# A change to a kernel

A Trainium2 kernel in raw Bass. Each change is traced through the code before it is run; then its result is given, and at the end why.

## The inputs

From the reference program:

~~~python
kernel_name = 'mk_adj_ffn_d1_adj_r2_d27da9'
~~~

The reference program's inputs, by name, type and shape:

~~~text
x: float32 [64, 128, 256]
adj: int32 [128, 128]
L0_gnn_W: float32 [256, 128]
L0_gnn_a: float32 [2, 128, 1]
L0_ffn_gate_w: float32 [16, 256]
L0_ffn_expert_bias: float32 [16]
L0_ffn_shared_gate_up: float32 [512, 256]
L0_ffn_shared_down: float32 [256, 256]
L0_ffn_expert_gate_up: float32 [16, 512, 256]
L0_ffn_expert_down: float32 [16, 256, 256]
~~~

## The kernel

This version passes the check below. Parts that the changes do not touch are left out, as marked.

~~~python
from contextlib import ExitStack
import concourse.bass as bass
from concourse import mybir
ALU = mybir.AluOpType
ACT = mybir.ActivationFunctionType
AX_X = mybir.AxisListType.X
F32 = mybir.dt.float32
F32R = mybir.dt.float32r
BF16 = mybir.dt.bfloat16
I32 = mybir.dt.int32
U32 = mybir.dt.uint32
P = 128
TILES = 64
TOKENS = TILES * P
D = 256
KD = D // P
O = 128
FF = 256
KF = FF // P
E = 16
TOP = 3
EPS = 1e-5
SLOPE = 0.2
NEG = -1e9
GS = 4
GROUPS = TILES // GS
REGION = TOKENS + P
TAG, GATE = D, D + E
ROW = D + 2 * E
LIST_ROWS = E * REGION + P
NO_ROW = 4 * TOKENS * TOP
SLOTS = (TOKENS * TOP + E * (P - 1)) // P
SLOTS += -SLOTS % 4
WIDE = 2 * FF
WX = KD * WIDE + KF * D
RING = 4
C_ID, C_LOW = 0, P
C_IOTA = 2 * P
C_BASE = C_IOTA + E
C_TAG = C_BASE + E
C_TILE = C_TAG + GS
C_PAD = C_TILE + 2
C_ONE = C_PAD + ROW
C_MOVE = C_ONE + E
C_ALL = C_MOVE + E
LN1_STEPS, ATT_STEPS, X1_STEPS, ROUTE_STEPS, POS_STEPS = 7, 3, 9, 13, 4
GROUP_SCATTERS = GS * TOP
# ... lines 48 to 62 left out
def build(nc, x, adj, w, wt, at, gate_wt, bias, weights, consts, out):
    with ExitStack() as ctx:
        def sb(name, shape, dt):
            return ctx.enter_context(nc.sbuf_tensor(name, shape, dt))
        def sem(name):
            return ctx.enter_context(nc.semaphore(name))
        def wait(eng, s, value):
            if not (isinstance(value, int) and value <= 0):
                eng.wait_ge(s, value)
        def wait_alone(eng, s, value):
            value = value if isinstance(value, int) else eng.to_reg(value)
            eng.wait_ge(s_const, 16 * CONSTS)
            eng.wait_ge(s, value)
        lists = nc.dram_tensor("lists", [LIST_ROWS, ROW], F32).ap()
        split_w = nc.dram_tensor("split_w", [E, P, 2, WX], F32).ap()
        routed = nc.dram_tensor("routed", [TOKENS * TOP, D], F32).ap()
        routed_t = routed.rearrange("(t p k) d -> t p (k d)", p=P, k=TOP)
        X1 = sb("X1", [P, TILES, D], F32)
        ln2 = sb("ln2", [P, TILES, 2], F32)
        cs = sb("cs", [P, C_ALL], F32)
        ident = cs[:, C_ID:C_ID + P]
        ring = sb("ring", [P, RING, 2, WX], F32R)
        shared = sb("shared", [P, 2, WX], F32R)
        table = sb("table", [1, 4, 2 * P], I32)
        counts_i = sb("counts_i", [1, E], I32)
# ... lines 88 to 129 left out
        before = sb("before", [P, 2, E], BF16)
# ... lines 131 to 155 left out
        bank = [ctx.enter_context(nc.psum_tensor(f"bank{i}", [P, 512], F32)) for i in range(8)]
# ... lines 157 to 186 left out
        s_x2 = sem("x2_ready")
        s_t2 = sem("x2_transposed")
        s_x2T = sem("x2T_ready")
        s_lg = sem("logits")
        s_ez = sem("exp_logits")
        s_rt = sem("route_steps")
        s_rk = sem("ranks")
        s_pos = sem("position_steps")
        s_scat = [sem(f"scattered{i}") for i in range(2)]
        s_cnt = sem("counts")
        s_tb = sem("table_steps")
        s_rows = sem("table_rows")
        s_pad = [sem(f"padded{i}") for i in range(2)]
        s_xl = [sem(f"list_tile_loaded{i}") for i in range(4)]
        s_w = sem("expert_weights_loaded")
        s_xsh = sem("shared_tile_ready")
        s_tx = sem("tile_transposed")
        s_xh = sem("tile_high")
        s_xlo = sem("tile_low")
        s_gu = sem("gate_up")
        s_sg = sem("gate_ready")
        s_hid = sem("hidden_ready")
        s_th = sem("hidden_transposed")
        s_hh = sem("hidden_high")
        s_hl = sem("hidden_low")
        s_dn = sem("down")
        s_y = sem("result_ready")
        s_dest = sem("dest_ready")
        s_ys = [sem(f"result_scattered{i}") for i in range(4)]
        s_yl = [sem(f"routed_loaded{i}") for i in range(4)]
        s_acc = sem("routed_added")
        s_fin = sem("tile_finished")
        s_store = sem("stored")
        CONSTS = 7
        xg = x.rearrange("(g j) p d -> g p j d", j=GS)
        def each_group(eng, body):
            for n in range(-4, 2):
                body(n, n % 2, n // 2)
            with eng.Fori(1, (GROUPS - 4) // 2) as i:
                body(2 * i, 0, i)
                body(2 * i + 1, 1, i)
            for n in range(GROUPS - 4, GROUPS):
                body(n, n % 2, n // 2)
        def ahead(n, p, r, lag):
            if isinstance(n, int) and not 0 <= n + lag < GROUPS:
                return None
            return n + lag, (p + lag) % 2, r + (p + lag) // 2
        def stages(eng, *parts):
            def step(n, p, r):
                for lag, part in parts:
                    g = ahead(n, p, r, lag)
                    if g is not None:
                        part(*g)
            each_group(eng, step)
        def each_tile(eng, body):
            total = SLOTS + TILES
            for j in range(0, 8):
                body(j, j % 4, j // 4, True)
            with eng.Fori(2, SLOTS // 4 - 1) as i:
                for u in range(4):
                    body(4 * i + u, u, i, True)
            for j in range(SLOTS - 4, SLOTS + 4):
                body(j, j % 4, j // 4, j < SLOTS)
            with eng.Fori(SLOTS // 4 + 1, total // 4 - 1) as i:
                for u in range(4):
                    body(4 * i + u, u, i, False)
            for j in range(total - 4, total + 1):
                body(j, j % 4, j // 4, False)
        def kind(j, in_b, lag):
            if not isinstance(j, int):
                return "list" if in_b else "shared"
            return "list" if 0 <= j + lag < SLOTS else "shared" if SLOTS <= j + lag < SLOTS + TILES else None
        block = ctx.enter_context(nc.Block())
        @block.sync
        def _(sp):
            for dst, src in ((cs[:], consts), (wts[:], wt), (ats[:], at), (gws[:], gate_wt), (bias_s[:], bias),
                             (adj_i[:], adj), (wext[:, :, 0:O], w)):
                sp.dma_start(dst, src).then_inc(s_const, 16)
            def load_x(c, p, r):
                wait(sp, s_x[p], 16 * r)
                sp.dma_start(X1[:, bass.ds(4 * c, 4), :], xg[bass.ds(c, 1)].squeeze(0)).then_inc(s_x[p], 16)
            def load_weights(m):
                wait(sp, s_wlo, m)
                sp.dma_start(wst[:], weights[bass.ds(m, 1)].squeeze(0)).then_inc(s_win, 16)
            def store_weights(e, p, r):
                sp.wait_ge(s_whi, e + 2)
                sp.wait_ge(s_wlo, e + 2)
                sp.dma_start(split_w[bass.ds(e, 1)].squeeze(0), ring[:, p].bitcast(F32)).then_inc(s_wout[p], 16)
            for c in range(4):
                load_x(c, c % 2, c // 2)
            load_weights(0)
            with sp.Fori(2, GROUPS // 2) as i:
                for p in range(2):
                    load_x(2 * i + p, p, i)
            def expert_weights(n, p, r):
                load_weights(n + 1)
                store_weights(n, p, r)
            stages(sp, (0, expert_weights))
            sp.wait_ge(s_rows, 1)
            pad = cs[:, C_PAD:C_PAD + ROW]
            sp.dma_start(lists[E * REGION:E * REGION + P, :], pad).then_inc(s_pad[0], 16)
            for e in range(0, E, 2):
                c = sp.value_load(counts_i[0:1, e:e + 1], min_val=0, max_val=TOKENS)
                sp.dma_start(lists[bass.ds(c + e * REGION, P), :], pad).then_inc(s_pad[0], 16)
            sp.wait_ge(s_wout[0], 16 * (E // 2))
            sp.wait_ge(s_wout[1], 16 * (E // 2))
            for e in range(RING - 1):
                wait(sp, s_w, 16 * e)
                sp.dma_start(ring[:, e].bitcast(F32), split_w[e]).then_inc(s_w, 16)
            sp.wait_ge(s_scat[0], 16 * GROUP_SCATTERS * (GROUPS // 2))
            sp.wait_ge(s_scat[1], 16 * GROUP_SCATTERS * (GROUPS // 2))
            sp.wait_ge(s_pad[0], 16 * (E // 2 + 1))
            sp.wait_ge(s_pad[1], 16 * (E // 2))
            first_row = sp.alloc_register("first_row")
            def load_tile(j, u):
                sp.reg_load(first_row, table[0:1, 1, bass.ds(j, 1)])
                row = sp.snap(first_row, min_val=0, max_val=E * REGION)
                wait(sp, s_tx, j - 3)
                wait(sp, s_dest, j - 3)
                sp.dma_start(xs[u][:], lists[bass.ds(row, P), :]).then_inc(s_xl[u], 16)
            def next_expert(j):
                first = sp.value_load(table[0:1, 2, bass.ds(j, 1)], min_val=0, max_val=1)
                with sp.If(first == 1):
                    e = sp.value_load(table[0:1, 0, bass.ds(j, 1)], min_val=0, max_val=E - RING)
                    sp.wait_ge(s_dn, j)
                    sp.wait_ge(s_w, 16 * (e + RING - 1))
                    sp.dma_start(ring[:, bass.ds((e + RING - 1) % RING, 1)].squeeze(1).bitcast(F32),
                                 split_w[bass.ds(e + RING - 1, 1)].squeeze(0)).then_inc(s_w, 16)
                with sp.Else():
                    pass
            for j in range(3):
                load_tile(j, j)
            def step_b(j, u, r, in_b):
                ahead = 3
                if isinstance(j, int) and j == 0:
                    sp.wait_ge(s_w, 16 * (RING - 1))
                    sp.dma_start(ring[:, RING - 1].bitcast(F32), split_w[RING - 1]).then_inc(s_w, 16)
                elif kind(j, in_b, 0) == "list":
                    next_expert(j)
                if kind(j, in_b, ahead) == "list":
                    load_tile(j + ahead, (u + ahead) % 4)
                if kind(j, in_b, 0) == "shared":
                    if isinstance(j, int) and j == SLOTS:
                        for i in range(4):
                            sp.wait_ge(s_ys[i], 16 * (SLOTS // 4))
                    wait(sp, s_fin, 2 * (j - SLOTS - 3) - 1)
                    sp.dma_start(yr[:, u], routed_t[bass.ds(j - SLOTS, 1)].squeeze(0)).then_inc(s_yl[u], 16)
                if kind(j, in_b, -4) == "shared":
                    sp.wait_ge(s_fin, 2 * (j - SLOTS - 3))
                    sp.dma_start(out[bass.ds(j - SLOTS - 4, 1)].squeeze(0),
                                 X1[:, bass.ds(j - SLOTS - 4, 1)].squeeze(1)).then_inc(s_store, 16)
            each_tile(sp, step_b)
            for t in range(TILES - 3, TILES):
                sp.wait_ge(s_fin, 2 * t + 2)
                sp.dma_start(out[t], X1[:, t]).then_inc(s_store, 16)
            sp.wait_ge(s_store, 16 * TILES)
        @block.gpsimd
        def _(pool):
            def scatter(a, p, r):
                wait_alone(pool, s_pos, POS_STEPS * a + POS_STEPS)
                for j in range(GS):
                    for k in range(TOP):
                        i = TOP * j + k
                        nc.gpsimd.indirect_dma_start(
                            out=lists, out_offset=bass.IndirectOffsetOnAxis(ap=pos[p][:, i:i + 1], axis=0),
                            in_=x2[p][:, j, :], in_offset=None).then_inc(s_scat[p], 16)
            stages(pool, (0, scatter))
            def take_dest(j, u, r):
                wait_alone(pool, s_xl[u], 16 * r + 16)
                wait(pool, s_ys[u], 16 * r)
                e = pool.value_load(table[0:1, 0, bass.ds(j, 1)], min_val=0, max_val=E - 1)
                nc.gpsimd.tensor_copy(dest[u][:], xs[u][:, bass.ds(e + TAG, 1)])
                nc.gpsimd.tensor_copy(gate_j[u][:], xs[u][:, bass.ds(e + GATE, 1)]).then_inc(s_dest, 1)
            def scatter_y(j, u):
                wait_alone(pool, s_y, j + 1)
                pool.wait_ge(s_dest, j + 1)
                nc.gpsimd.indirect_dma_start(
                    out=routed, out_offset=bass.IndirectOffsetOnAxis(ap=dest[u][:, 0:1], axis=0),
                    in_=ysb[u][:], in_offset=None, bounds_check=TOKENS * TOP - 1,
                    oob_is_err=False).then_inc(s_ys[u], 16)
            def add_routed(t, u, r0):
                pool.wait_ge(s_yl[u], 16 * r0 + 16)
                for k in range(1, TOP):
                    if k > 1:
                        pool.wait_ge(s_acc, (TOP - 1) * t + k - 1)
                    nc.gpsimd.tensor_tensor(yr[:, u, 0:D], yr[:, u, 0:D], yr[:, u, k * D:(k + 1) * D],
                                            ALU.add).then_inc(s_acc, 1)
            pool.wait_ge(s_rows, 1)
            take_dest(0, 0, 0)
            def step_b(j, u, r, in_b):
                if kind(j, in_b, -1) == "list":
                    scatter_y(j - 1, (u - 1) % 4)
                if kind(j, in_b, 1) == "list":
                    take_dest(j + 1, (u + 1) % 4, r + (u + 1) // 4)
                if kind(j, in_b, 0) == "shared":
                    add_routed(j - SLOTS, u, r - SLOTS // 4)
            each_tile(pool, step_b)
        @block.scalar
        def _(act):
            nc.scalar.preload_act_table_set("natural_log_exp_and_others")
            act.wait_ge(s_const, 16 * CONSTS)
            def split_high(m, p, r):
                act.wait_ge(s_win, 16 * m + 16)
                if isinstance(m, int) and m == 0:
                    nc.scalar.activation(shared[:, 0], wst[:], ACT.Copy).then_inc(s_whi, 1)
                    return
                wait(act, s_wout[p], 16 * r)
                nc.scalar.activation(ring[:, p, 0], wst[:], ACT.Copy).then_inc(s_whi, 1)
            def guess(steps, ln_steps, count, nw, g):
                act.wait_ge(ln_steps, count)
                nc.scalar.activation(nw[:, 1], nw[:, 0], ACT.Ln).then_inc(steps, 1)
                act.wait_ge(steps, 2 * g + 1)
                nc.scalar.activation(nw[:, 2], nw[:, 1], ACT.Exp, scale=-0.5).then_inc(steps, 1)
            def guess1(g, p, r):
                guess(s_ex1, s_ln1, LN1_STEPS * g + 3, nw1, g)
            def guess2(b, p, r):
                guess(s_ex2, s_x1, X1_STEPS * b + 5, nw2, b)
            def exp_logits(a, p, r):
                act.wait_ge(s_lg, a + 1)
                wait(act, s_rt, ROUTE_STEPS * (a - 1) + 1)
                nc.scalar.activation(ez[:].rearrange("p j e -> p (j e)"), p_lg, ACT.Exp, scale=-1.0).then_inc(s_ez, 1)
            def slope(b, p, r):
                act.wait_ge(s_nb, b + 1)
                nc.scalar.activation(att[:].rearrange("p j n -> p (j n)"), p_n[:], ACT.Copy, scale=SLOPE).then_inc(s_slope, 1)
            def exp_scores(b, p, r):
                act.wait_ge(s_att, ATT_STEPS * b + ATT_STEPS)
                wait(act, s_tp, b)
                for j in range(GS):
                    last = nc.scalar.activation(prob[:, j], att[:, j], ACT.Exp, bias=nmax[:, j:j + 1],
                                                accum_out=psums[:, j:j + 1])
                last.then_inc(s_exp, 1)
            def norm1(c, p, r):
                act.wait_ge(s_ln1, LN1_STEPS * c + LN1_STEPS)
                wait(act, s_t1, c - 1)
                for j in range(GS):
                    last = nc.scalar.activation(xn1[:, p, j], X1[:, bass.ds(4 * c + j, 1)].squeeze(1), ACT.Identity,
                                                bias=ln1[:, p, j, 1:2], scale=ln1[:, p, j, 0:1])
                last.then_inc(s_xn1, 1)
            def copy_probT(b, p, r):
                act.wait_ge(s_tp, b + 1)
                wait(act, s_out, b)
                nc.scalar.activation(probT[:].rearrange("p j e -> p (j e)"), p_pt[:], ACT.Copy).then_inc(s_pT, 1)
            def copy_xnT(c, p, r):
                act.wait_ge(s_t1, c + 1)
                wait(act, s_h, c)
                nc.scalar.activation(xnT[:, 0], p_t[0][:], ACT.Copy)
                nc.scalar.activation(xnT[:, 1], p_t[1][:], ACT.Copy).then_inc(s_xnT, 1)
            def copy_h(c, p, r):
                act.wait_ge(s_h, c + 1)
                wait(act, s_out, c - 1)
                wait(act, s_x1, X1_STEPS * (c - 2) + 2)
                for i in range(2):
                    last = nc.scalar.activation(hsb[:, p, 2 * i:2 * i + 2],
                                                p_h[i][:, 0:2 * (O + 2)].rearrange("p (j n) -> p j n", j=2), ACT.Copy)
                last.then_inc(s_hsb, 1)
            def norm2(b, p, r):
                act.wait_ge(s_x1, X1_STEPS * b + X1_STEPS)
                wait(act, s_scat[p], 16 * GROUP_SCATTERS * r)
                for j in range(GS):
                    t = 4 * b + j
                    last = nc.scalar.activation(x2[p][:, j, 0:D], X1[:, bass.ds(t, 1)].squeeze(1), ACT.Identity,
                                                bias=ln2[:, bass.ds(t, 1), 1], scale=ln2[:, bass.ds(t, 1), 0])
                last.then_inc(s_x2, 1)
            def copy_x2T(b, p, r):
                act.wait_ge(s_t2, b + 1)
                wait(act, s_lg, b)
                nc.scalar.activation(x2T[:, 0], p_t[0][:], ACT.Copy)
                nc.scalar.activation(x2T[:, 1], p_t[1][:], ACT.Copy).then_inc(s_x2T, 1)
            def split_next(n, p, r):
                split_high(n + 1, p, r)
            split_high(0, 0, 0)
            stages(act, (2, slope), (3, norm1), (1, guess2), (3, copy_xnT), (2, exp_scores), (3, copy_h), (2, copy_probT),
                   (1, norm2), (1, copy_x2T), (4, guess1), (0, split_next), (1, exp_logits))
            act.wait_ge(s_rows, 1)
            for e in range(1, E, 2):
                c = act.value_load(counts_i[0:1, e:e + 1], min_val=0, max_val=TOKENS)
                act.dma_start(lists[bass.ds(c + e * REGION, P), :], cs[:, C_PAD:C_PAD + ROW]).then_inc(s_pad[1], 16)
            def tile_high(j, u):
                act.wait_ge(s_tx, j + 1)
                nc.scalar.activation(xTh[:, u % 2].rearrange("p k t -> p (k t)"), p_xT[u % 2][:, 0:D],
                                     ACT.Copy).then_inc(s_xh, 1)
            def hidden_high(j, u):
                act.wait_ge(s_th, j + 1)
                nc.scalar.activation(hTh[:, u % 2].rearrange("p k t -> p (k t)"), p_hT[u % 2][:, 0:FF],
                                     ACT.Copy).then_inc(s_hh, 1)
            def silu(j, u):
                act.wait_ge(s_gu, j + 1)
                nc.scalar.activation(gate[:, u % 2], p_gu[u % 2][:, 0:FF], ACT.Silu).then_inc(s_sg, 1)
            def result(j, u, r):
                act.wait_ge(s_dn, j + 1)
                wait(act, s_ys[u], 16 * r)
                act.wait_ge(s_dest, j + 1)
                nc.scalar.activation(ysb[u][:], p_y[u % 2][:, 0:D], ACT.Copy, scale=gate_j[u][:, 0:1]).then_inc(s_y, 1)
            def norm_shared(j, u):
                t = j - SLOTS
                wait(act, s_tx, j - 3)
                if isinstance(j, int) and j < SLOTS + 4:
                    act.wait_ge(s_dest, j - 3)
                nc.scalar.activation(xs[u][:, 0:D], X1[:, bass.ds(t, 1)].squeeze(1), ACT.Identity,
                                     bias=ln2[:, bass.ds(t, 1), 1], scale=ln2[:, bass.ds(t, 1), 0]).then_inc(s_xsh, 1)
            tile_high(0, 0)
            tile_high(1, 1)
            def step_b(j, u, r, in_b):
                if kind(j, in_b, -1):
                    hidden_high(j - 1, (u - 1) % 4)
                if kind(j, in_b, 3) == "shared":
                    norm_shared(j + 3, (u + 3) % 4)
                if kind(j, in_b, 0):
                    silu(j, u)
                if kind(j, in_b, 2):
                    tile_high(j + 2, (u + 2) % 4)
                if kind(j, in_b, -1) == "list":
                    result(j - 1, (u - 1) % 4, r + (u - 1) // 4)
            each_tile(act, step_b)
        @block.vector
        def _(dve):
            dve.wait_ge(s_const, 16 * CONSTS)
            nc.vector.tensor_copy(low_ones[:, 0:P], cs[:, C_LOW:C_LOW + P])
            nc.vector.memset(low_ones[:, P:2 * P], 1.0)
            nc.vector.memset(before[:, 0], 0.0)
            nc.vector.tensor_copy(tagbase[:], cs[:, C_TAG:C_TAG + GS])
            nc.vector.tensor_scalar(mask[:], adj_i[:], -1.0, 1.0, ALU.mult, ALU.add).then_inc(s_prep, 1)
            dve.wait_ge(s_prep, 1)
            nc.vector.tensor_scalar(mask[:], mask[:], NEG, None, ALU.mult).then_inc(s_prep, 1)
            dve.wait_ge(s_wa, 1)
            nc.vector.tensor_copy(wext[:, :, O:O + 2],
                                  p_h[0][:, 0:2 * KD].rearrange("p (k c) -> p k c", k=KD)).then_inc(s_prep, 1)
            def split_low(m, p):
                dve.wait_ge(s_whi, m + 1)
                first = isinstance(m, int) and m == 0
                dst = shared if first else ring[:, p]
                nc.vector.tensor_tensor(dst[:, 1], wst[:], dst[:, 0].bitcast(F32), ALU.subtract).then_inc(s_wlo, 1)
            def attention(b, p, r):
                dve.wait_ge(s_slope, b + 1)
                at0 = ATT_STEPS * b
                pn = p_n[:].rearrange("p (j n) -> p j n", j=GS)
                nc.vector.tensor_tensor(att[:], att[:], pn, ALU.max).then_inc(s_att, 1)
                dve.wait_ge(s_att, at0 + 1)
                nc.vector.tensor_tensor(att[:], att[:], mask[:].unsqueeze(1).to_broadcast([P, GS, P]),
                                        ALU.add).then_inc(s_att, 1)
                dve.wait_ge(s_att, at0 + 2)
                nc.vector.tensor_reduce(nmax[:], att[:], AX_X, ALU.max, negate=True).then_inc(s_att, 1)
            def stats1(c, p, r):
                wait_alone(dve, s_x[p], 16 * r + 16)
                at0 = LN1_STEPS * c
                for j in range(GS):
                    last = nc.vector.bn_stats(st[:, j], X1[:, bass.ds(4 * c + j, 1)].squeeze(1))
                last.then_inc(s_ln1, 1)
                wait_alone(dve, s_ln1, at0 + 1)
                for j in range(GS):
                    last = nc.vector.bn_aggr(mv[:, j], st[:, j])
                last.then_inc(s_ln1, 1)
                dve.wait_ge(s_ln1, at0 + 2)
                nc.vector.tensor_scalar(nw1[:, 0], mv[:, :, 1], EPS, None, ALU.add).then_inc(s_ln1, 1)
            def newton(steps, at0, nw, mean, scale, shift):
                nc.vector.scalar_tensor_tensor(nw[:, 3], nw[:, 0], -0.5, nw[:, 2], ALU.mult, ALU.mult).then_inc(steps, 1)
                dve.wait_ge(steps, at0 + 1)
                nc.vector.tensor_tensor(nw[:, 4], nw[:, 3], nw[:, 2], ALU.mult).then_inc(steps, 1)
                dve.wait_ge(steps, at0 + 2)
                nc.vector.scalar_tensor_tensor(scale, nw[:, 4], 1.5, nw[:, 2], ALU.add, ALU.mult).then_inc(steps, 1)
                dve.wait_ge(steps, at0 + 3)
                nc.vector.scalar_tensor_tensor(shift, mean, -1.0, scale, ALU.mult, ALU.mult).then_inc(steps, 1)
            def newton1(c, p, r):
                dve.wait_ge(s_ex1, 2 * c + 2)
                wait(dve, s_xn1, c - 1)
                newton(s_ln1, LN1_STEPS * c + 3, nw1, mv[:, :, 0], ln1[:, p, :, 0], ln1[:, p, :, 1])
            def add_graph(b, p, r):
# ... lines 554 to 573 left out
            def newton2(b, p, r):
                dve.wait_ge(s_ex2, 2 * b + 2)
                newton(s_x1, X1_STEPS * b + 5, nw2, mv2[:, :, 0], ln2[:, bass.ds(4 * b, GS), 0],
                       ln2[:, bass.ds(4 * b, GS), 1])
            def route(a, p, r):
# ... lines 579 to 602 left out
                dve.wait_ge(s_rt, at0 + 7)
                with nc.allow_low_precision("zeros and ones"):
                    nc.vector.tensor_reduce(taken[:], onehot[:].rearrange("p j k e -> p j e k"), AX_X,
                                            ALU.add).then_inc(s_rt, 1)
# ... lines 607 to 641 left out
            def split_next(n, p, r):
                split_low(n + 1, p)
# ... lines 644 to 663 left out
            nc.vector.tensor_tensor(tmp3[:], ended[:], cs[:, C_MOVE:C_MOVE + E].unsqueeze(1).to_broadcast([P, 2, E]),
                                    ALU.mult)
            nc.vector.tensor_reduce(ej[:, 0], ended[:], AX_X, ALU.add)
            nc.vector.tensor_tensor(tmp2[:], ended[:], ntf[:].unsqueeze(1).to_broadcast([P, 2, E]),
                                    ALU.mult).then_inc(s_tb, 1)
            dve.wait_ge(s_tb, 7)
            nc.vector.tensor_reduce(tv[:, 3], tmp3[:], AX_X, ALU.add)
            nc.vector.tensor_reduce(ej[:, 1], tmp2[:], AX_X, ALU.add).then_inc(s_tb, 1)
            dve.wait_ge(s_tb, 8)
            nc.vector.tensor_tensor(ej[:, 2], jt, ej[:, 1], ALU.subtract)
            nc.vector.tensor_tensor(ej[:, 3], jt, ej[:, 1], ALU.is_equal)
            nc.vector.tensor_scalar(ej[:, 4], ej[:, 0], float(REGION), None, ALU.mult)
            nc.vector.tensor_scalar(ej[:, 6], ej[:, 0], float(E - RING), None, ALU.is_le)
            nc.vector.tensor_scalar(tv[:, 0], ej[:, 0], float(E - 1), None, ALU.min).then_inc(s_tb, 1)
            dve.wait_ge(s_tb, 9)
            nc.vector.scalar_tensor_tensor(ej[:, 5], ej[:, 2], float(P), ej[:, 4], ALU.mult, ALU.add)
            nc.vector.tensor_tensor(tv[:, 2], ej[:, 3], ej[:, 6], ALU.mult).then_inc(s_tb, 1)
            dve.wait_ge(s_tb, 10)
            nc.vector.tensor_scalar(tv[:, 1], ej[:, 5], float(E * REGION), None, ALU.min).then_inc(s_tb, 1)
            dve.wait_ge(s_tb, 12)
            nc.vector.tensor_copy(table[:, 0:2].rearrange("p v j -> p (v j)"), bank[6][0:1, :])
            nc.vector.tensor_copy(table[:, 2:4].rearrange("p v j -> p (v j)"), bank[5][0:1, :]).then_inc(s_rows, 1)
            def weights_in(j):
                e = dve.value_load(table[0:1, 0, bass.ds(j, 1)], min_val=0, max_val=E - 1)
                dve.wait_ge(s_w, 16 * (e + 1))
            def tile_low(j, u):
                dve.wait_ge(s_xh, j + 1)
                nc.vector.tensor_tensor(xTl[:, u % 2].rearrange("p k t -> p (k t)"), p_xT[u % 2][:, 0:D],
                                        xTh[:, u % 2].rearrange("p k t -> p (k t)").bitcast(F32),
                                        ALU.subtract).then_inc(s_xlo, 1)
            def hidden_low(j, u):
                dve.wait_ge(s_hh, j + 1)
                nc.vector.tensor_tensor(hTl[:, u % 2].rearrange("p k t -> p (k t)"), p_hT[u % 2][:, 0:FF],
                                        hTh[:, u % 2].rearrange("p k t -> p (k t)").bitcast(F32),
                                        ALU.subtract).then_inc(s_hl, 1)
            def multiply(j, u):
                dve.wait_ge(s_sg, j + 1)
                nc.vector.tensor_tensor(hid[:, u % 2], p_gu[u % 2][:, FF:WIDE], gate[:, u % 2],
                                        ALU.mult).then_inc(s_hid, 1)
            def finish(j, u):
                t = j - SLOTS
                xt = X1[:, bass.ds(t, 1)].squeeze(1)
                dve.wait_ge(s_acc, (TOP - 1) * (t + 1))
                dve.wait_ge(s_xsh, t + 1)
                nc.vector.tensor_tensor(xt, yr[:, u, 0:D], xt, ALU.add).then_inc(s_fin, 1)
                dve.wait_ge(s_fin, 2 * t + 1)
                dve.wait_ge(s_dn, j + 1)
                nc.vector.tensor_tensor(xt, p_y[u % 2][:, 0:D], xt, ALU.add).then_inc(s_fin, 1)
            dve.wait_ge(s_rows, 1)
            weights_in(0)
            tile_low(0, 0)
            weights_in(1)
            tile_low(1, 1)
            def step_b(j, u, r, in_b):
                if kind(j, in_b, -1):
                    hidden_low(j - 1, (u - 1) % 4)
                if kind(j, in_b, 0):
                    multiply(j, u)
                if kind(j, in_b, 2) == "list":
                    weights_in(j + 2)
                if kind(j, in_b, 2):
                    tile_low(j + 2, (u + 2) % 4)
                if kind(j, in_b, -1) == "shared":
                    finish(j - 1, (u - 1) % 4)
            each_tile(dve, step_b)
        @block.tensor
        def _(pe):
            pe.wait_ge(s_const, 16 * CONSTS)
            for k in range(KD):
                last = nc.tensor.matmul(p_h[0][:, 2 * k:2 * k + 2], wts[:, k * P:(k + 1) * P], ats[:],
                                        start=True, stop=True)
            last.then_inc(s_wa, 1)
            pe.wait_ge(s_prep, 3)
            def score_sums(b, p, r):
                pe.wait_ge(s_hsb, b + 1)
                wait(pe, s_pT, b)
                for j in range(GS):
                    dst = p_n[:, j * P:(j + 1) * P]
                    nc.tensor.matmul(dst, hsb[:, p, j, O + 1:O + 2].to_broadcast([P, P]), ident, start=True, stop=False)
                    last = nc.tensor.matmul(dst, ident, hsb[:, p, j, O:O + 1].to_broadcast([P, P]),
                                            start=False, stop=True)
                last.then_inc(s_nb, 1)
            def transpose_prob(b, p, r):
                pe.wait_ge(s_exp, b + 1)
                for j in range(GS):
                    last = nc.tensor.transpose(p_pt[:, j * P:(j + 1) * P], prob[:, j], ident)
                last.then_inc(s_tp, 1)
            def transpose_xn1(c, p, r):
                pe.wait_ge(s_xn1, c + 1)
                wait(pe, s_x2T, c - 2)
                wait(pe, s_xnT, c)
                for k in range(KD):
                    for j in range(GS):
                        last = nc.tensor.transpose(p_t[k][:, j * P:(j + 1) * P], xn1[:, p, j, k * P:(k + 1) * P], ident)
                last.then_inc(s_t1, 1)
            def attend(b, p, r):
                pe.wait_ge(s_pT, b + 1)
                wait(pe, s_x1, X1_STEPS * (b - 1) + 2)
                for j in range(GS):
                    last = nc.tensor.matmul(p_o[:, j * O:(j + 1) * O], probT[:, j], hsb[:, p, j, 0:O],
                                            start=True, stop=True)
                last.then_inc(s_out, 1)
            def ranks(a, p, r):
                pe.wait_ge(s_rt, ROUTE_STEPS * a + 8)
                nc.tensor.matmul(p_rk, lower, taken[:].rearrange("p j e -> p (j e)"), start=True, stop=False)
                for j in range(GS - 1):
                    n = GS - 1 - j
                    nc.tensor.matmul(p_rk[:, (j + 1) * E:].rearrange("p (j e) -> p j e", j=n), ones,
                                     taken[:, j:j + 1].to_broadcast([P, n, E]), start=False, stop=False)
                nc.tensor.matmul(p_rk.rearrange("p (j e) -> p j e", j=GS), ones,
                                 before[:, p:p + 1].to_broadcast([P, GS, E]), start=False, stop=True).then_inc(s_rk, 1)
            def project(c, p, r):
                pe.wait_ge(s_xnT, c + 1)
                wait(pe, s_hsb, c)
                for j in range(GS):
                    for k in range(KD):
                        last = nc.tensor.matmul(p_h[j // 2][:, (j % 2) * (O + 2):(j % 2 + 1) * (O + 2)],
                                                xnT[:, k, j * P:(j + 1) * P], wext[:, k],
                                                start=(k == 0), stop=(k == KD - 1))
                last.then_inc(s_h, 1)
            def transpose_x2(b, p, r):
                pe.wait_ge(s_x2, b + 1)
                for k in range(KD):
                    for j in range(GS):
                        last = nc.tensor.transpose(p_t[k][:, j * P:(j + 1) * P], x2[p][:, j, k * P:(k + 1) * P], ident)
                last.then_inc(s_t2, 1)
            def logits(b, p, r):
                pe.wait_ge(s_x2T, b + 1)
                wait(pe, s_ez, b)
                for j in range(GS):
                    for k in range(KD):
                        last = nc.tensor.matmul(p_lg[:, j * E:(j + 1) * E], x2T[:, k, j * P:(j + 1) * P], gws[:, k],
                                                start=(k == 0), stop=(k == KD - 1))
                last.then_inc(s_lg, 1)
# ... lines 798 to 802 left out
            pe.wait_ge(s_tb, 11)
            for v in range(4):
                for h in range(2):
                    at0 = (v % 2) * 2 * P + h * P
                    last = nc.tensor.matmul(bank[6 - v // 2][0:1, at0:at0 + P], tv[:, v, h:h + 1], ident,
                                            start=True, stop=True)
            last.then_inc(s_tb, 1)
            pe.wait_ge(s_rows, 1)
            def transpose_tile(j, u, r, what):
                if what == "list":
                    pe.wait_ge(s_xl[u], 16 * r + 16)
                else:
                    pe.wait_ge(s_xsh, j - SLOTS + 1)
                for k in range(KD):
                    last = nc.tensor.transpose(p_xT[u % 2][:, k * P:(k + 1) * P], xs[u][:, k * P:(k + 1) * P], ident)
                last.then_inc(s_tx, 1)
            ring_w = ring[:].rearrange("p r h c -> p (r h c)")
            places = [pe.alloc_register(f"place{i}") for i in range(4)]
            def load_place(j, u):
                pe.reg_load(places[u], table[0:1, 3, bass.ds(j, 1)])
            def product(dst, xh, xl, u, what, at0, width, first, last_one):
                if what == "shared":
                    wh, wl = (shared[:, h, at0:at0 + width] for h in range(2))
                else:
                    place = pe.snap(places[u], min_val=0, max_val=(RING - 1) * 2 * WX)
                    wh, wl = (ring_w[:, bass.ds(place + (h * WX + at0), width)] for h in range(2))
                nc.tensor.matmul(dst, xh, wh, start=first, stop=False)
                nc.tensor.matmul(dst, xl, wh, start=False, stop=False)
                return nc.tensor.matmul(dst, xh, wl, start=False, stop=last_one)
            def gate_up(j, u, what, k):
                if k == 0:
                    pe.wait_ge(s_xlo, j + 1)
                last = product(p_gu[u % 2][:, 0:WIDE], xTh[:, u % 2, k], xTl[:, u % 2, k], u, what, k * WIDE, WIDE,
                               k == 0, k == KD - 1)
                if k == KD - 1:
                    last.then_inc(s_gu, 1)
            def transpose_hidden(j, u):
                pe.wait_ge(s_hid, j + 1)
                for k in range(KF):
                    last = nc.tensor.transpose(p_hT[u % 2][:, k * P:(k + 1) * P], hid[:, u % 2, k * P:(k + 1) * P], ident)
                last.then_inc(s_th, 1)
            def down(j, u, what):
                pe.wait_ge(s_hl, j + 1)
                for k in range(KF):
                    last = product(p_y[u % 2][:, 0:D], hTh[:, u % 2, k], hTl[:, u % 2, k], u, what,
                                   KD * WIDE + k * D, D, k == 0, k == KF - 1)
                last.then_inc(s_dn, 1)
            load_place(0, 0)
            transpose_tile(0, 0, 0, "list")
            transpose_tile(1, 1, 0, "list")
            def step_b(j, u, r, in_b):
                what = kind(j, in_b, 0)
                if what:
                    gate_up(j, u, what, 0)
                if kind(j, in_b, -1):
                    transpose_hidden(j - 1, (u - 1) % 4)
                if what:
                    gate_up(j, u, what, 1)
                if kind(j, in_b, 2):
                    transpose_tile(j + 2, (u + 2) % 4, r + (u + 2) // 4, kind(j, in_b, 2))
                if kind(j, in_b, 1) == "list":
                    load_place(j + 1, (u + 1) % 4)
                if kind(j, in_b, -1):
                    down(j - 1, (u - 1) % 4, kind(j, in_b, -1))
            each_tile(pe, step_b)
def kernel(x, adj, L0_gnn_W, L0_gnn_a, L0_ffn_gate_w, L0_ffn_expert_bias, L0_ffn_shared_gate_up,
           L0_ffn_shared_down, L0_ffn_expert_gate_up, L0_ffn_expert_down):
    import numpy as np
    import concourse.bacc as bacc
    from concourse.bass_utils import run_bass_kernel_spmd
    def chunks(a):
        n, kp, m = a.shape
        return a.reshape(n, kp // P, P, m).transpose(0, 2, 1, 3).reshape(n, P, -1)
    gate_up = np.concatenate([np.asarray(L0_ffn_shared_gate_up)[None], np.asarray(L0_ffn_expert_gate_up)])
    down = np.concatenate([np.asarray(L0_ffn_shared_down)[None], np.asarray(L0_ffn_expert_down)])
    weights = np.concatenate([chunks(gate_up.transpose(0, 2, 1)), chunks(down.transpose(0, 2, 1))], axis=2)
    w = np.asarray(L0_gnn_W)
    arrays = {
        "x": np.asarray(x),
        "adj": np.asarray(adj),
        "w": chunks(w[None])[0].reshape(P, KD, O),
        "wt": w.T,
        "at": np.asarray(L0_gnn_a)[:, :, 0].T,
        "gate_wt": chunks(np.asarray(L0_ffn_gate_w).T[None])[0].reshape(P, KD, E),
        "bias": np.broadcast_to(np.asarray(L0_ffn_expert_bias), (P, E)),
        "weights": weights,
        "consts": constants(),
    }
    arrays = {f"in_{k}": np.ascontiguousarray(v) for k, v in arrays.items()}
    nc = bacc.Bacc("TRN2", target_bir_lowering=False, num_devices=1)
    aps = [nc.dram_tensor(k, v.shape, mybir.dt.from_np(v.dtype), kind="ExternalInput").ap() for k, v in arrays.items()]
    out = nc.dram_tensor("out_0", (TILES, P, D), F32, kind="ExternalOutput").ap()
    build(nc, *aps, out)
    r = run_bass_kernel_spmd(nc, [arrays], core_ids=[0])
    return r.results[0]["out_0"]
~~~

## The check

Each version is built for the chip and then run in the instruction-level simulator with its race detector on. The run must end, and the outputs must be finite and agree with the reference within bounds. A version can fail by a data race, a semaphore race, a deadlock, NaN or inf, wrong values, a read of memory that it has not written, or a refusal by the build. The simulator fills memory that was never written with NaN and refuses most reads of bytes that still belong to an earlier tile.

## Change 1, to the kernel above

~~~diff
--- before.py
+++ after.py
@@ -238,6 +238,7 @@
                     if g is not None:
                         part(*g)
             each_group(eng, step)
+        DRAIN = 3
         def each_tile(eng, body):
             total = SLOTS + TILES
             for j in range(0, 8):
@@ -250,7 +251,7 @@
             with eng.Fori(SLOTS // 4 + 1, total // 4 - 1) as i:
                 for u in range(4):
                     body(4 * i + u, u, i, False)
-            for j in range(total - 4, total + 1):
+            for j in range(total - 4, total + DRAIN):
                 body(j, j % 4, j // 4, False)
         def kind(j, in_b, lag):
             if not isinstance(j, int):
@@ -321,10 +322,10 @@
                 if isinstance(j, int) and j == 0:
                     sp.wait_ge(s_w, 16 * (RING - 1))
                     sp.dma_start(ring[:, RING - 1].bitcast(F32), split_w[RING - 1]).then_inc(s_w, 16)
-                elif kind(j, in_b, 0) == "list":
-                    next_expert(j)
                 if kind(j, in_b, ahead) == "list":
                     load_tile(j + ahead, (u + ahead) % 4)
+                if kind(j, in_b, 0) == "list" and not (isinstance(j, int) and j < 3):
+                    next_expert(j - 2)
                 if kind(j, in_b, 0) == "shared":
                     if isinstance(j, int) and j == SLOTS:
                         for i in range(4):
@@ -372,14 +373,13 @@
                     nc.gpsimd.tensor_tensor(yr[:, u, 0:D], yr[:, u, 0:D], yr[:, u, k * D:(k + 1) * D],
                                             ALU.add).then_inc(s_acc, 1)
             pool.wait_ge(s_rows, 1)
-            take_dest(0, 0, 0)
             def step_b(j, u, r, in_b):
-                if kind(j, in_b, -1) == "list":
-                    scatter_y(j - 1, (u - 1) % 4)
-                if kind(j, in_b, 1) == "list":
-                    take_dest(j + 1, (u + 1) % 4, r + (u + 1) // 4)
-                if kind(j, in_b, 0) == "shared":
-                    add_routed(j - SLOTS, u, r - SLOTS // 4)
+                if kind(j, in_b, -3) == "list":
+                    scatter_y(j - 3, (u - 3) % 4)
+                if kind(j, in_b, 0) == "list":
+                    take_dest(j, u, r)
+                if kind(j, in_b, -3) == "shared":
+                    add_routed(j - 3 - SLOTS, (u - 3) % 4, r + (u - 3) // 4 - SLOTS // 4)
             each_tile(pool, step_b)
         @block.scalar
         def _(act):
@@ -487,6 +487,8 @@
             tile_high(0, 0)
             tile_high(1, 1)
             def step_b(j, u, r, in_b):
+                if kind(j, in_b, -3) == "list":
+                    result(j - 3, (u - 3) % 4, r + (u - 3) // 4)
                 if kind(j, in_b, -1):
                     hidden_high(j - 1, (u - 1) % 4)
                 if kind(j, in_b, 3) == "shared":
@@ -495,8 +497,6 @@
                     silu(j, u)
                 if kind(j, in_b, 2):
                     tile_high(j + 2, (u + 2) % 4)
-                if kind(j, in_b, -1) == "list":
-                    result(j - 1, (u - 1) % 4, r + (u - 1) // 4)
             each_tile(act, step_b)
         @block.vector
         def _(dve):
@@ -715,6 +715,8 @@
             weights_in(1)
             tile_low(1, 1)
             def step_b(j, u, r, in_b):
+                if kind(j, in_b, -3) == "shared":
+                    finish(j - 3, (u - 3) % 4)
                 if kind(j, in_b, -1):
                     hidden_low(j - 1, (u - 1) % 4)
                 if kind(j, in_b, 0):
@@ -723,8 +725,6 @@
                     weights_in(j + 2)
                 if kind(j, in_b, 2):
                     tile_low(j + 2, (u + 2) % 4)
-                if kind(j, in_b, -1) == "shared":
-                    finish(j - 1, (u - 1) % 4)
             each_tile(dve, step_b)
         @block.tensor
         def _(pe):
@@ -858,12 +858,12 @@
                     transpose_hidden(j - 1, (u - 1) % 4)
                 if what:
                     gate_up(j, u, what, 1)
+                if kind(j, in_b, -2):
+                    down(j - 2, (u - 2) % 4, kind(j, in_b, -2))
                 if kind(j, in_b, 2):
                     transpose_tile(j + 2, (u + 2) % 4, r + (u + 2) // 4, kind(j, in_b, 2))
                 if kind(j, in_b, 1) == "list":
                     load_place(j + 1, (u + 1) % 4)
-                if kind(j, in_b, -1):
-                    down(j - 1, (u - 1) % 4, kind(j, in_b, -1))
             each_tile(pe, step_b)
 def kernel(x, adj, L0_gnn_W, L0_gnn_a, L0_ffn_gate_w, L0_ffn_expert_bias, L0_ffn_shared_gate_up,
            L0_ffn_shared_down, L0_ffn_expert_gate_up, L0_ffn_expert_down):
~~~

### Trace

1. The hunks in order.
 - `each_tile`: the tail becomes `range(total - 4, total + DRAIN)` with `DRAIN = 3`, for all five engines.
 - sync: `load_tile(j+3)` now precedes `next_expert(j - 2)`, which runs only for j≥3 (`xs`, `ring`, `s_w`, `s_dn`).
 - gpsimd: the early `take_dest(0,0,0)` is gone. `scatter_y` has lag -3, `take_dest` lag 0 and `add_routed` lag -3 (`dest`, `gate_j`, `yr`, `s_dest`, `s_ys`, `s_acc`).
 - scalar: `result` moves from lag -1, last, to lag -3, first (`p_y`, `ysb`, `s_y`).
 - vector: `finish` moves from lag -1, last, to lag -3, first (`X1`, `p_y`, `s_fin`).
 - tensor: `down` goes from lag -1 to lag -2, before `transpose_tile` (`p_y`, `hTh`, `hTl`, `places`, `s_dn`).

2. Numbers. TOKENS*TOP = 24576, and adding 16*127 = 2032 gives 26608. Divided by 128 this is 207, rounded up to SLOTS = 208, so total = 272. The trips are j = 0..7, 8..203 (Fori 2..50), 204..211, 212..267 (Fori 53..66), then 268..274. The old tail ended at 272. Inside the Foris, `kind` ignores the lag. In the first, lag -3 gives 5..200, all list. In the second, lag -3 gives 209..264 and lag -4 gives 208..263, all shared. The labels hold.

3. Can `down` overwrite `p_y` before it is read? PE step j writes `p_y[j%2]` for tile j-2; the previous user is tile j-4. `down(j-2)` waits `s_hl >= j-1`, which is `hidden_low(j-2)` on vector step j-1, itself behind `hidden_high(j-2)` on scalar step j-1. In that scalar step `result(j-4)` comes first, and for shared tiles `finish(j-4)` comes first in vector step j-1. The Trainium skill's PSUM page calls those queues strict FIFO. The reader precedes the increment; this closes.

4. `hTh[(j-1)%2]` is rewritten by `hidden_high(j-1)`, which waits `s_th >= j`. That transpose sits in PE step j, after `down(j-3)` in PE step j-1, and the Trainium skill's TensorE page states that matmuls complete in program order. `hTl` follows through `s_hh`. `places[(u-2)%4]` is loaded at step j-3 and overwritten at step j+1, after its use at step j. Both are safe.

5. Do `dest` and `gate_j` survive four slots? `take_dest(j)` waits `s_ys[u] >= 16*r`, the scatter of tile j-4 issued on pool step j-1. That scatter waited `s_y >= j-3`, so `result(j-4)` had already read `gate_j[u]`. The arguments check: j=4, u=0, r=1 gives tile 1, slot 1, r=0. `ysb[u]` is guarded by the same count in `result`.

6. Cycle hunt, middle trip j=100.
 - Sync `load_tile(103)` needs `s_tx >= 100` and `s_dest >= 100`, i.e. `take_dest(99)` on pool step 99.
 - That follows `scatter_y(96)`, which needs `result(96)`, first on scalar step 99, which needs `down(96)` on PE step 98.
 - PE step 98 needs `s_xlo >= 99` (vector step 96), `s_hid >= 98` and `s_hl >= 97` (vector step 97, from scalar step 97).
 Every edge points to an earlier step. First trip: pool step 0 does `take_dest(0)`, needing only the prologue load. No cycle.

7. `next_expert(j-2)` waits `s_dn >= j-2`, met by `down(j-3)` on PE step j-1. For first slot m it waits `s_dn >= m`, so expert e-1's last tile is finished before its ring slot is overwritten by e+3. Slot m=0 is handled by the j==0 branch, as before. m = 206 and 207 are never examined. That matters only if an expert e≤12 begins there, leaving at most the last two slots for it and all later experts. The table index j-2 stays in range.

8. Boundary. Sync at j=208 waits for all `s_ys` at 16*52. The last scatter, tile 207, is on pool step 210, behind `result(207)` on scalar step 210 and `down(207)` on PE step 209. None of these needs a routed load: the first `add_routed` is pool step 211 with r0 = 52+0-52 = 0, and the first `finish` is vector step 211. `norm_shared(211)` on scalar step 208 needs `s_dest >= 208`, reached on pool step 207. No deadlock.

9. `yr[u]`: the load for t waits `s_fin >= 2*(t-3)-1`, the first addition of `finish(t-4)`, vector step 208+t-1. That addition is the last reader of `yr[u]`. `finish(t)` still waits `s_xsh`, so `X1[t]` is not altered under `norm_shared`. This place stays ordered.

10. The longer tail. Which steps need it? `down(271)` falls at 273, while `add_routed` and `finish` for tile 271 fall at 274, so those streams drain fully. Sync runs the same `each_tile`. Its store is `if kind(j, in_b, -4) == "shared"`, writing `out[j-SLOTS-4]`. At j=272 that is t=60, where the old loop stopped. Now j=273 gives 269, shared, t=61, and j=274 gives 270, shared, t=62.

11. After the loop the unchanged lines run: `for t in range(TILES - 3, TILES)` with `sp.dma_start(out[t], X1[:, t])`, t = 61, 62, 63. Hence `out[61]` and `out[62]` are each written by two DMAs. Is anything between the pairs ordering them? The waits are `s_fin >= 124` at j=273, `s_fin >= 126` at j=274, then `s_fin >= 124` and `>= 126` again. Those order the `X1` producer before each store. No wait on `s_store` lies between. The Trainium skill's DMA page says two DMAs through the same engine or queue are not ordered in their writes; only the completion semaphore orders them. This is an unordered write-write pair in DRAM on every run, though the bytes are equal.

12. The count is off too. Stores number 63 in the loop plus 3 after it, 66, so `s_store` reaches 1056, while the last line waits for `16 * TILES` = 1024. Partial increments of different stores can meet that wait with a store still in flight. That is a semaphore ambiguity, reached after the double write of `out[61]`.

13. Weighing. The re-lagged pipeline itself holds, and the values would be right. The certain fault is the overlapping DRAM stores to `out[61]` and then `out[62]`, met before the loose final wait on `s_store`. The forecast is a data race, with the semaphore race as the runner-up.

Verdict before the run: it fails with a data race (chance of passing: 6 in 100).

### Result

The version failed with a data race.

~~~text
RaceCondition: Single-core race (core 0)
WRITE(out_0) without proper synchronization with prior op WRITE(out_0) that updates stored to 992, but this WRITE only waited on stored >= 928. Both are SDMA packets (numbered per (queue, engine) ring, over the whole run, in the order their producers registered them): prior is packets on HWDGE queue of SP (qSPDynamicHW) engines 0,1,2,3,4,5,6,7,8,9,10,11,12,13,14,15 (#414 on engine 0); current is packets on HWDGE queue of SP (qSPDynamicHW) engines 0,1,2,3,4,5,6,7,8,9,10,11,12,13,14,15 (#416 on engine 0): same ring (engine 0), but no packet from #414 up to (not including) #416 carries DMB or WB, [cut]
Prior Instruction I-1227 :  SP DMACopy wait:S[tile_finished]>=124 out=[dt.float32@out_0_set+1998848:[[256, 128], [1, 256]]] in=[dt.float32@X1_set+15616:[[16384, 128], [1, 256]]] queue=qSPDynamicHW mode=Copy oob_is_err=True cce_op=AluOpType.bypass single_packet=False ant_dge_precooked=True  update:S[stored]+=16
Current Instruction I-1231 :  SP DMACopy wait:S[tile_finished]>=124 out=[dt.float32@out_0_set+1998848:[[256, 128], [1, 256]]] in=[dt.float32@X1_set+15616:[[16384, 128], [1, 256]]] queue=qSPDynamicHW mode=Copy oob_is_err=True cce_op=AluOpType.bypass single_packet=False ant_dge_precooked=True  update:S[stored]+=16
~~~

## Trying a fix

Step 11 found it: offset 1998848 is 61 * 32768, so I-1227 (j=273) and I-1231 (after the loop) both write `out[61]`. The first brings `stored` to 992, 16 * 62; nothing waits for it. The unchanged `range(TILES - 3, TILES)` must start at 63.

~~~diff
--- before.py
+++ after.py
@@ -338,5 +338,5 @@
                                  X1[:, bass.ds(j - SLOTS - 4, 1)].squeeze(1)).then_inc(s_store, 16)
             each_tile(sp, step_b)
-            for t in range(TILES - 3, TILES):
+            for t in range(TILES + DRAIN - 4, TILES):
                 sp.wait_ge(s_fin, 2 * t + 2)
                 sp.dma_start(out[t], X1[:, t]).then_inc(s_store, 16)
~~~

The loop stores t = 0 to 62, the last at j=274, and the new range starts at 64 + 3 - 4 = 63. Each tile is stored once, and 64 stores make exactly the 1024 that the final wait asks for. The lags and the longer tail stay. The race stopped the run near its end, so the remaining risk is mostly in the values. Chance of passing: 94 in 100.

The patched version passed the check.

The run confirms that storing t = 61 and 62 once each clears the race and that the outputs pass with the new lags; it was not run on a chip. The patch cures the fault, adds no wait and gives up no overlap. The skip of slots 206 and 207 in `next_expert` is not proven for other inputs.

## Why change 1 failed

The rule that decides the case is in the Trainium skill's DMA page: a shared queue does not order two DMA writes, and only the completion semaphore does. Before the change the loop's last store was t = 60 and the remainder began at 61, so no two stores met in `out` and none needed such a wait.

On a chip the reported pair writes equal bytes from finished `X1`, so it alone should not spoil values. The surplus of stores could let the final wait pass while one is in flight. Whether results would suffer is not run.

The trace in hindsight. The forecast was right. Step 11 decided it, using step 10's count. Step 6 has one false phrase, "Every edge points to an earlier step": `scatter_y(96)` on pool step 99 waits for `result(96)` on scalar step 99, the same step. That edge still closes no cycle, since `result(96)` needs only PE step 98 and pool steps before 99. Step 12's second fault is real in the code (66 stores against a wait for 64), though the message does not report it; the patched version has 64 and lacks it. Step 7 leaned on a guess about the token spread for slots 206 and 207; that skip stays in the patched version, so these inputs did not expose it.

To carry over. When a shared loop's tail is lengthened for some engines, recount every engine's body over the added trips, and check that the hand-written remainder after the loop starts where it now stops and that its total matches the final semaphore wait.
